# A change to a kernel

A Trainium2 kernel in raw Bass. Each change is traced through the code before it is run; then its result is given, and at the end why.

## The inputs

The reference program's inputs, by name, type and shape:

~~~text
x: float32 [3125, 32]
src: int32 [100000]
dst: int32 [100000]
edge_attr_4: float32 [100000, 4]
L0_gnn_W1: float32 [64, 64]
L0_gnn_b1: float32 [64]
L0_gnn_W2: float32 [64, 128]
L0_gnn_b2: float32 [128]
L0_gnn_W3: float32 [128, 64]
L0_gnn_b3: float32 [64]
L0_gnn_W4: float32 [64, 32]
L0_gnn_b4: float32 [32]
L2_gnn_weight: float32 [32, 32]
L2_gnn_bias: float32 [32]
L3_gnn_Wl1: float32 [32, 256]
L3_gnn_Wr1: float32 [32, 256]
L3_gnn_att1: float32 [8, 32]
L3_gnn_b1: float32 [32]
L3_gnn_g1: float32 [32]
L3_gnn_be1: float32 [32]
L3_gnn_Wl2: float32 [32, 256]
L3_gnn_Wr2: float32 [32, 256]
L3_gnn_att2: float32 [8, 32]
L3_gnn_b2: float32 [32]
L3_gnn_g2: float32 [32]
L3_gnn_be2: float32 [32]
L3_gnn_Wl3: float32 [32, 256]
L3_gnn_Wr3: float32 [32, 256]
L3_gnn_att3: float32 [8, 32]
L3_gnn_b3: float32 [32]
L3_gnn_g3: float32 [32]
L3_gnn_be3: float32 [32]
~~~

## The kernel

This version passes the check below. Parts that the changes do not touch are left out, as marked.

~~~python
from contextlib import ExitStack
import numpy as np
import concourse.bass as bass
from concourse import mybir
ALU = mybir.AluOpType
ACT = mybir.ActivationFunctionType
AX = mybir.AxisListType
F32 = mybir.dt.float32
BF16 = mybir.dt.bfloat16
I32 = mybir.dt.int32
F16 = mybir.dt.float16
P = 128
N = 3125
C = 32
E = 100000
W = -(-N // P)
LAST = N - (W - 1) * P
BLOCK = 256
BLOCKS = -(-E // BLOCK)
STEPS = -(-(BLOCKS + W - 1) // 8) * 8
SLOTS = 2 * STEPS
G = SLOTS // 8
HALF = G // 2
ROWS = 4
NO_NODE = 8191
HID = 64
H = 8
HC = H * C
LAYERS = 3
PIECES = 16
PIECE = 4
CHUNK = PIECES * PIECE
CHUNKS = SLOTS // CHUNK
Q = SLOTS // PIECES
LAG = 10
SPAN = 512
HALF_W = 13
FOLD = SPAN // P
GROUPS = -(-W // FOLD)
DENSE = [g for g in range(G) if 7 * g % 16 >= 9]
PLAIN = [g for g in range(G) if 7 * g % 16 < 9]
ND, NP, NS = len(DENSE), len(PLAIN), 4 * len(DENSE)
ITEMS = [x for i in range(NS) for x in [("dense", i)] + [("plain", p) for p in range(NP * i // NS, NP * (i + 1) // NS)]]
BIG = 1e30
EPS = 1e-5
TAB = C + 3 * C // 2
ZC = HC + H
HK = C + 1
PC = H * HK
# ... lines 50 to 55 stand in the diff
        def sb(name, shape, dt=F32):
            return ctx.enter_context(nc.sbuf_tensor(name, shape, dt))
        def sem(name):
            return ctx.enter_context(nc.semaphore(name))
        ps = ctx.enter_context(nc.psum_tensor("ps", [P, 8, 512], F32))
# ... lines 61 to 63 left out
        r_dram = nc.dram_tensor("r_dram", [STEPS, BLOCK], F16).ap()
        hot_dram = nc.dram_tensor("hot_dram", [G, P, 8 * P], F32).ap()
        X = sb("X", [P, W, C])
        XQ = sb("XQ", [P, QUADS * P])
        T1 = XQ[:, 0:W * C].rearrange("p (w c) -> p w c", c=C)
        T2 = sb("T2", [P, W, C])
        nodecol = sb("nodecol", [P, 12, W])
        acc = sb("acc", [P, W, 272])
        idx = sb("idx", [P, SLOTS], I32)
        dloc = sb("dloc", [P, SLOTS])
# ... lines 74 to 76 left out
        newF = sb("newF", [P, Q, P], BF16)
        newR = sb("newR", [P, Q, P], BF16)
# ... lines 79 to 86 left out
        lanes = sb("lanes", [P, FOLD])
        below = sb("below", [P, 4])
        xT = sb("xT", [P, 2, 512])
        ident = sb("ident", [P, P])
        identb = sb("identb", [P, P], BF16)
        iota = sb("iota", [P, P])
        ones = sb("ones", [P, P])
# ... lines 94 to 104 stand in the diff
        wstk = [sb(f"wstk{l}", [P, 2, C]) for l in range(LAYERS)]
        attblk = [sb(f"attblk{l}", [P, 2, 7 * H]) for l in range(LAYERS)]
        linblk = [sb(f"linblk{l}", [P, 7 * H]) for l in range(LAYERS)]
        attrow = [sb(f"attrow{l}", [P, HC]) for l in range(LAYERS)]
        brow = [sb(f"brow{l}", [P, 3, C]) for l in range(LAYERS)]
        w1less = sb("w1less", [P, HID])
# ... lines 111 to 115 left out
        ahead = sb("ahead", [1, 2, H, PIECES + 1])
        behind = sb("behind", [1, 2, H, PIECES + 1])
# ... lines 118 to 120 left out
        anyF = sb("anyF", [P, CHUNKS])
        anyR = sb("anyR", [P, CHUNKS])
        firsts = sb("firsts", [1, 2, CHUNKS])
# ... lines 124 to 126 left out
        spanhot = sb("spanhot", [P, HALF, GROUPS], BF16)
# ... lines 128 to 131 left out
        lastmask = sb("lastmask", [P, 1])
        empty = sb("empty", [P, W])
# ... lines 134 to 140 stand in the diff
        rest = hotf[:, 4 * W * H:4 * W * H + W * C].rearrange("p (w c) -> p w c", w=W)
        tabf = hotf[:, 0:W * TAB]
        tab = tabf.rearrange("p (w c) -> p w c", w=W)
        tabparts = tabf.bitcast(BF16).rearrange("p (w c) -> p w c", w=W)
        accf = acc[:, :, :].rearrange("p w c -> p (w c)")
# ... lines 146 to 154 left out
        o0, o1, o2 = region0[:, :], region1[:, :], region2[:, :]
# ... lines 156 to 165 left out
        src_a, src_b = nodeslots[:, 0, :], nodeslots[:, 1, :]
        srchot = o1[:, 0:8 * (P + W)].bitcast(BF16).rearrange("p (r j c) -> p r j c", r=2, j=8)
# ... lines 168 to 174 stand in the diff
        d_half = turned[:, 0, :].bitcast(F16).rearrange("p (g r) -> p g r", g=4)
        tab0 = o0[:, 0:W * 48].bitcast(BF16).rearrange("p (w c) -> p w c", w=W)
        cand0 = o0[:, 1200:1200 + GROUPS * C].rearrange("p (g c) -> p g c", g=GROUPS)
        bt0 = [o0[:, 1424 + 2048 * k:1424 + 2048 * (k + 1)].bitcast(BF16).rearrange("p (k n e) -> p k n e", k=FOLD, n=8)
# ... lines 179 to 183 left out
        rline = [o0[:, 512 * k:512 * (k + 1)].bitcast(F16) for k in range(2)]
# ... lines 185 to 193 left out
        IOTA, DEG, GB, DB = 5, 7, 2, (4, 6)
# ... lines 195 to 207 left out
        lg, upto, most_, weight = (o1[:, 4352 + 512 * k:4352 + 512 * (k + 1)] for k in range(4))
# ... lines 209 to 215 left out
        YC = accf[:, 0:QUADS * P]
# ... lines 217 to 237 left out
        flags_copied = sem("flags_copied")
# ... lines 239 to 247 left out
        bt0_made, one0_read, one0_picked, one0_kept = sem("bt0_made"), sem("one0_read"), sem("one0_picked"), sem("one0_kept")
        x0_made, tab0_kept = sem("x0_made"), sem("tab0_kept")
# ... lines 250 to 255 stand in the diff
        rz_made, l_summed, lg_copied = sem("rz_made"), sem("l_summed"), sem("lg_copied")
        heads_made, tails_turned = sem("heads_made"), sem("tails_turned")
# ... lines 258 to 279 left out
        r_in = [sem(f"r_in{b}") for b in range(2)]
        dhot_in = [sem(f"dhot_in{b}") for b in range(2)]
        rows_in4 = [sem(f"rows_in{q}") for q in range(4)]
        bt_made, dense_read, picked_made = sem("bt_made"), sem("dense_read"), sem("picked_made")
# ... lines 284 to 289 left out
        small_asked, small_turned, small_copied = sem("small_asked"), sem("small_turned"), sem("small_copied")
        small_summed = sem("small_summed")
# ... lines 292 to 295 left out
        scaled, norm_turned, x_given, tab_copied = sem("scaled"), sem("norm_turned"), sem("x_given"), sem("tab_copied")
        h3_biased, linked = sem("h3_biased"), sem("linked")
# ... lines 298 to 317 left out
        def pool_attention(pool, l):
            pool.wait_ge(table_stored, 16 * (l + 4))
            for g in range(G):
# ... lines 321 to 324 left out
                for j, s in enumerate(piece_slots(g)[0:8 - g % 2]):
                    pool.indirect_dma_start(
# ... lines 327 to 332 stand in the diff
                if at >= 4:
                    pool.wait_ge(plain_summed, at - 3)
# ... lines 335 to 339 left out
        def _(pool):
            pool.iota(iota[:, :], [[1, P]], 0, 0, allow_small_or_imprecise_dtypes=True).then_inc(consts_made, 1)
            pool.memset(ones[:, :], 1.0).then_inc(consts_made, 1)
            pool.wait_ge(consts_made, 2)
            pool.affine_select(ident[:, :], ones[:, :], [[-1, P]], ALU.is_equal, 0.0, 0, 1).then_inc(consts_made, 1)
            pool.iota(step4, [[P, 4]], 0, 1, allow_small_or_imprecise_dtypes=True
                      ).then_inc(consts_made, 1)
            pool.iota(lastmask[:, :], [[0, 1]], 0, 1, allow_small_or_imprecise_dtypes=True).then_inc(consts_made, 1)
            pool.iota(lane[:, :], [[0, 1]], 0, 1, allow_small_or_imprecise_dtypes=True).then_inc(consts_made, 1)
# ... lines 349 to 415 left out
        def sp_attention(sp, l):
# ... lines 417 to 434 left out
            def numbers_for(c):
# ... lines 436 to 438 left out
                if at >= 2:
                    sp.wait_ge(bt1_made, FOLD * (at - 1))
# ... lines 441 to 448 left out
            for u in range(G + LAG):
                if u % 8 == 5:
                    numbers_for(u // 8 + 2)
                if u + 2 < G:
# ... lines 453 to 467 stand in the diff
        def store_table(sp, n):
            sp.wait_ge(table_ready, n + 1)
            sp.wait_ge(tab_copied, n)
            sp.dma_start(table.rearrange("(w p) c -> p w c", p=P), tab[:, :, :]).then_inc(table_stored, 16)
        weights = [
# ... lines 473 to 484 stand in the diff
            weights += [(wcat[l][k * C:(k + 1) * C, k // 2, 0:HC], (Wl, Wr)[k % 2]) for k in range(4)]
            weights += [(attblk[l][hh * C:(hh + 1) * C, t, 3 * H + 4 * t + hh:3 * H + 4 * t + hh + 1],
                         att[4 * t + hh, :].rearrange("(p a) -> p a", a=1))
                        for t in range(2) for hh in range(4)]
            weights += [(wsum[l][q * C:(q + 1) * C, 0:HC], (Wr, Wl)[q % 2]) for q in range(4)]
            weights += [(attrow[l][:, :], flat.partition_broadcast(P))]
# ... lines 491 to 496 left out
        def _(sp):
# ... lines 498 to 504 left out
            sp.dma_start(X[:, 0:W - 1, :], x[0:(W - 1) * P, :].rearrange("(w p) c -> p w c", p=P)).then_inc(x_in, 16)
            sp.dma_start(X[0:LAST, W - 1, :], x[(W - 1) * P:N, :]).then_inc(x_in, 16)
            sp.wait_ge(weights_zeroed, 2 + 3 * LAYERS)
# ... lines 508 to 511 left out
            for g in range(4):
                ns = min(P, STEPS - P * g)
# ... lines 514 to 521 stand in the diff
                store_table(sp, 3 + l)
                if l == 0:
                    sp.dma_start(x0_dram, X[:, :, :].rearrange("p w c -> p (w c)")).then_inc(x0_stored, 16)
                sp_attention(sp, l)
            sp.wait_ge(x0_stored, 16)
            sp.wait_ge(bt1_made, FOLD * CHUNKS * LAYERS)
            sp.dma_start(T2[:, :, :].rearrange("p w c -> p (w c)"), x0_dram).then_inc(x0_in, 16)
            sp.wait_ge(table_ready, 4 + LAYERS)
            sp.dma_start(out[0:(W - 1) * P, :].rearrange("(w p) c -> p w c", p=P), X[:, 0:W - 1, :]).then_inc(out_stored, 16)
            sp.dma_start(out[(W - 1) * P:N, :], X[0:LAST, W - 1, :]).then_inc(out_stored, 16)
# ... lines 532 to 543 left out
        def act_attention(act, l):
# ... lines 545 to 557 left out
            def weights_of(k):
# ... lines 559 to 561 left out
                to = px[k % 2].rearrange("p (a j) c -> p a j c", a=2)
# ... lines 563 to 567 left out
            for u in range(G + LAG):
# ... lines 569 to 584 left out
                if phase == 1 and 0 <= done < CHUNKS:
                    act.wait_ge(d_made, l * CHUNKS + done + 1)
                    act.activation(weight, weight, ACT.Exp).then_inc(weight_made, 1)
# ... lines 588 to 592 left out
        def act_degree(act):
            for g in range(G):
# ... lines 595 to 597 left out
                for j in range(8):
                    last_ = act.activation(srchot[:, b, j, 0:P], iota[:, :], ACT.Abs, bias=src_b[:, 8 * g + j:8 * g + j + 1])
                last_.then_inc(src_abs, 1)
# ... lines 601 to 611 stand in the diff
            act.activation(tab[:, :, 0:C], (T1[:, :, :] if n < 3 else X[:, :, :]), ACT.Copy).then_inc(tab_copied, 1)
        def act_root(act, n):
            act.wait_ge(root_asked, n + 1)
            act.activation(root[:, 0:powers[n].shape[1]], powers[n], ACT.Sqrt).then_inc(root_done, 1)
        @block.scalar
        def _(act):
# ... lines 618 to 623 left out
            act.wait_ge(weights_zeroed, 2 + 3 * LAYERS)
# ... lines 625 to 627 left out
            for g in range(4):
                ns = min(P, STEPS - P * g)
                act.wait_ge(slots_turned, 4 + g + 1)
                for r, to in enumerate((prevf, nextf)):
                    for hf in range(2):
                        k = 2 * r + hf
                        act.activation(to.rearrange("p (s f) -> p s f", f=2)[:, P * g:P * g + ns, hf],
                                       ps[:, 2 * g + 1, k * P:k * P + ns], ACT.Copy).then_inc(slots_copied, 1)
            act.wait_ge(lasts_found, 1)
            for q in range(PIECE):
                act.activation(spreads[1].rearrange("p (c q) r h -> p c q r h", c=CHUNKS)[:, :, q, :, :],
                               last.rearrange("p (c r q) -> p c q r", c=CHUNKS, r=PIECES)[:, :, q, :].unsqueeze(3).broadcast_to(
                                   [P, CHUNKS, PIECES, H]), ACT.Copy, scale=-BIG).then_inc(lasts_spread, 1)
            for n in range(2 * Q // 4):
                act.wait_ge(flags_turned, n + 1)
                tile = (newF, newR)[n // (Q // 4)]
                k = n % (Q // 4)
# ... lines 645 to 651 stand in the diff
            act_degree(act)
# ... lines 653 to 659 stand in the diff
            for to, of in ((XQ[:, 0:512], ps[:, 2, :]), (XQ[:, 512:768], ps[:, 3, 0:256]), (XQ[0:C, 768:896], ps[0:C, 3, 256:384])):
                act.activation(to, of, ACT.Copy).then_inc(xq_made, 1)
            for l in range(LAYERS):
# ... lines 663 to 667 left out
                for n in range(YT):
                    c = min(4, 2 * W - 4 * n) * P
                    act.wait_ge(y_turned, l * YT + n + 1)
                    act.activation(yT[:, 512 * n:512 * n + c], ps[:, 1 + n % 6, 0:c], ACT.Copy).then_inc(y_copied, 1)
# ... lines 672 to 681 left out
        def pe_pass0(pe):
            def read_one(g):
# ... lines 684 to 687 left out
                for k in range(FOLD):
                    cols = len(range(k, W, FOLD)) * C
# ... lines 690 to 752 left out
        def pe_convolution(pe, pas):
            base, dbase = (pas - 1) * NP, (pas - 1) * ND
# ... lines 755 to 805 left out
            counted = 0
# ... lines 807 to 820 left out
        def pe_attention(pe, l):
# ... lines 822 to 874 left out
            def read_one(g):
# ... lines 876 to 880 left out
                for k in range(FOLD):
                    cols = len(range(k, W, FOLD)) * C
# ... lines 883 to 914 left out
            for u in range(G + LAG):
# ... lines 916 to 945 left out
                if phase == 0 and ends:
                    pe.wait_ge(heads_made, at + 1)
                    for m, col in enumerate((upto[:, 511:512], anyF[:, done:done + 1], most_[:, 0:1],
                                             anyR[:, done:done + 1])):
                        pe.transpose(ps[0:1, MISC, m * P:(m + 1) * P], col, ident[:, :]).then_inc(tails_turned, 1)
# ... lines 951 to 964 left out
                if phase == 1 and ends:
                    pe.wait_ge(lasts_made, at + 1)
# ... lines 967 to 982 stand in the diff
            return ps[q * C:(q + 1) * C, 7 if i < 4 else 0, (i % 4) * P:(i % 4 + 1) * P]
        def pe_attention_out(pe, l):
            def project(i):
                pe.wait_ge(y_copied, l * YT + min(2 * i + 2, YT))
# ... lines 987 to 993 left out
            for n in range(YT):
# ... lines 995 to 1001 left out
                for k in range(4 * n, min(4 * n + 4, 2 * W)):
                    w, t = k // 2, k % 2
                    to = ps[:, 1 + n % 6, (k % 4) * P:(k % 4 + 1) * P]
# ... lines 1005 to 1024 left out
        def _(pe):
# ... lines 1026 to 1041 left out
            for n in range(2 * Q // 4):
                spread = spreads[n // (Q // 4)].rearrange("p q r h -> p q (r h)")
                if n >= 8:
                    pe.wait_ge(flags_copied, n - 7)
                if n == Q // 4:
                    pe.wait_ge(lasts_spread, PIECE)
                for k in range(4):
                    mm = pe.transpose(ps[:, n % 8, k * P:(k + 1) * P], spread[:, 4 * (n % (Q // 4)) + k, :], ident[:, :])
                mm.then_inc(flags_turned, 1)
# ... lines 1051 to 1063 stand in the diff
                mm = pe.transpose(ps[0:k, 2 + i // 4, (i % 4) * P:(i % 4 + 1) * P],
                                  X[:, 4 * i:4 * i + k // C, :].rearrange("p w c -> p (w c)"), ident[:, :])
            mm.then_inc(xq_turned, 1)
            for l in range(LAYERS):
                pe_attention(pe, l)
                pe_attention_out(pe, l)
        def wide(ap, cols):
            return ap.unsqueeze(2).broadcast_to([ap.shape[0], ap.shape[1], cols])
        def down(ap, k):
            return ap.unsqueeze(1).broadcast_to([ap.shape[0], k, ap.shape[1]])
        @block.vector
        def _(v):
            chain = [0]
            def link(ins):
                chain[0] += 1
                ins.then_inc(linked, 1)
                v.wait_ge(linked, chain[0])
            def tt(o, a, b, op):
                link(v.tensor_tensor(o, a, b, op))
            def ts(o, a, s1, s2, op0, op1=ALU.bypass):
                link(v.tensor_scalar(o, a, s1, s2, op0, op1))
            def stt(o, a, s_, b, op0, op1):
                link(v.scalar_tensor_tensor(o, a, s_, b, op0, op1))
            def cp(o, a):
                link(v.tensor_copy(o, a))
# ... lines 1089 to 1100 left out
            def layernorm(of):
                mean, var = nodecol[:, 1, :], nodecol[:, 2, :]
                link(v.tensor_reduce(mean, of, AX.X, ALU.add))
                ts(mean, mean, 1.0 / C, None, ALU.mult)
                tt(T2[:, :, :], of, wide(mean, C), ALU.subtract)
                tt(rest[:, :, :], T2[:, :, :], T2[:, :, :], ALU.mult)
                link(v.tensor_reduce(var, rest[:, :, :], AX.X, ALU.add))
                ts(var, var, 1.0 / C, EPS, ALU.mult, ALU.add)
                rsqrt()
                tt(X[:, :, :], T2[:, :, :], wide(var, C), ALU.mult)
            def give_table(of, first=False):
                hi, mid, lo = (tabparts[:, :, (2 + k) * C:(3 + k) * C] for k in range(3))
                if first:
                    cp(tab[:, :, 0:C], of)
                else:
                    v.sem_inc(x_given, 1)
                cp(hi, of)
                tt(T2[:, :, :], of, hi, ALU.subtract)
                cp(mid, T2[:, :, :])
                tt(lo, T2[:, :, :], mid, ALU.subtract)
                v.sem_inc(table_ready, 1)
            def out_parts():
                return [(slice(0, 16), ps[:, 7, :].rearrange("p (w c) -> p w c", c=C)),
                        (slice(16, W), ps[:, 0, 0:(W - 16) * C].rearrange("p (w c) -> p w c", c=C))]
            for t in [w1[:, :], w2[:, :, :]] + [w[:, :, :] for w in wcat] + [w[:, :, :] for w in attblk] + [w[:, :] for w in linblk]:
                v.memset(t, 0.0).then_inc(weights_zeroed, 1)
            v.memset(dst_i[:, (BLOCKS // P) * BLOCK:], NO_NODE).then_inc(x_zeroed, 1)
            v.memset(X[:, W - 1, :], 0.0).then_inc(x_zeroed, 1)
            v.memset(zeros[:, :], 0.0).then_inc(zeros_made, 1)
# ... lines 1130 to 1132 left out
            ts(win[:, 11, 0:W], iota[:, 0:W], -float(P), 0.5, ALU.mult, ALU.add)
            cp(dst_all, dst_i)
            v.sem_inc(dst_floated, 1)
# ... lines 1136 to 1139 left out
            v.sem_inc(counts_made, 1)
# ... lines 1141 to 1212 left out
            of = prevf.rearrange("p (c r q) -> p c q r", c=CHUNKS, r=PIECES)
            to = spreads[0].rearrange("p (c q) r h -> p c q r h", c=CHUNKS)
# ... lines 1215 to 1271 left out
            def pick0(g):
# ... lines 1273 to 1280 left out
                v.tensor_reduce(one0[:, g % 4, :], cand0.rearrange("p g c -> p c g"), AX.X, ALU.add).then_inc(one0_kept, 1)
            def bias0(g):
# ... lines 1283 to 1285 left out
                v.tensor_tensor(h3[:, :, 0:HID], ps[:, 7, :].rearrange("p (j c) -> p j c", j=8),
                                down(b3row[:, :], 8), ALU.add).then_inc(h3_biased, 1)
                v.wait_ge(h3_biased, g + 1)
                v.tensor_scalar(h3[:, :, 0:HID], h3[:, :, 0:HID], 0.0, None, ALU.max).then_inc(h3_made, 1)
            def add0(g):
# ... lines 1291 to 1293 left out
                for k, w in enumerate(windows):
                    at = acc[:, bass.ds(w, 1), 0:HID + 1].rearrange("p a c -> p (a c)")
# ... lines 1296 to 1301 stand in the diff
                    pairs_code()
                if n == 1:
                    cp(slint, src)
                    ts(slint, slint, 7, None, ALU.arith_shift_right)
                    cp(src_a, slint)
# ... lines 1307 to 1317 left out
                if n == 17:
                    ts(lastmask[:, :], lastmask[:, :], float(LAST), None, ALU.is_lt)
                if 18 <= n < 22:
                    q = n - 18
                    at = slice(q * C, (q + 1) * C)
                    cp(alike[at, :].rearrange("p (k c) -> p k c", k=4), down(ident[at, at], 4))
# ... lines 1324 to 1329 stand in the diff
            pick0(0)
            pick0(1)
            for s in range(G + 2):
# ... lines 1333 to 1341 left out
                    hot0(s)
                if 2 <= s % 8 < 6 and s // 8 + 1 < CHUNKS:
# ... lines 1344 to 1374 stand in the diff
                def add(w, cols, of, made, count):
                    at = acc[:, bass.ds(w, 1), 0:cols].rearrange("p a c -> p (a c)")
                    v.wait_ge(*order[0])
                    v.tensor_tensor(at, at, of, ALU.add).then_inc(made, 1)
                    order[0] = (made, count)
                def stationary(d, k):
                    if d >= dbase + ND:
                        return
                    b = d % 2
                    if k == 0:
                        v.wait_ge(r_in[b], 16 * (d // 2 + 1))
                        if d >= 2:
                            v.wait_ge(dense_read, 4 * (d - 1))
                            v.wait_ge(picked_made, 4 * (d - 1))
                        g = DENSE[d - dbase]
                        link(v.tensor_tensor(gmask[:, b, :, :], wide(grp[:, 8 * g:8 * g + 8], GROUPS),
                                             down(iota[:, 0:GROUPS], 8), ALU.is_equal))
                    v.tensor_scalar(bt[b][:, k, :], rline[b], lanes[:, k:k + 1], None, ALU.is_equal).then_inc(bt_made, 1)
                def pick(i):
                    d, at = dbase + i // 4, 2 * (i % 4)
                    v.wait_ge(dense_read, 4 * dbase + i + 1)
                    v.tensor_tensor(picked[d % 2][:, at:at + 2, :, :],
                                    ps[:, GB + i % 2, 0:2 * GROUPS * C].rearrange("p (j g c) -> p j g c", j=2, g=GROUPS),
                                    gmask[:, d % 2, at:at + 2, :].unsqueeze(3).broadcast_to([P, 2, GROUPS, C]), ALU.mult
                                    ).then_inc(picked_made, 1)
                    v.wait_ge(picked_made, 4 * dbase + i + 1)
                    if d >= 2:
                        v.wait_ge(dense_summed, 4 * (d - 1))
                    v.tensor_reduce(found32[:, d % 2, at:at + 2, :], picked[d % 2][:, at:at + 2, :, :].rearrange(
                        "p j g c -> p j c g"), AX.X, ALU.add).then_inc(found_made, 1)
                windows = {}
                def add_dense(i):
                    if i % 4 == 0:
                        windows["dense"] = found(DENSE[i // 4])
                    v.wait_ge(dense_summed, 4 * dbase + i + 1)
                    add(windows["dense"][i % 4], C, ps[:, DB[i % 2], 0:C], dense_added, 4 * dbase + i + 1)
                def plain_one_hot(p_):
                    if p_ >= NP:
                        return
                    at, g = base + p_, PLAIN[p_]
                    v.tensor_tensor(hotb[:, at % 2, :, :], wide(dloc[:, 8 * g:8 * g + 8], P), down(ps[:, IOTA, 0:P], 8),
                                    ALU.is_equal).then_inc(plain_hot, 1)
                def add_plain(p_):
                    at = base + p_
                    ws = found(PLAIN[p_])
                    v.wait_ge(plain_summed, at + 1)
                    for k, w in enumerate(ws):
                        add(w, 3 * C, ps[:, at % 2, k * 3 * C:(k + 1) * 3 * C], plain_added, 4 * at + k + 1)
                def degree_groups(g):
                    if g >= 2:
# ... lines 1425 to 1469 stand in the diff
            v.wait_ge(degree_summed, 1)
            ts(out_rs, ps[:, 7, 0:W], 1.0, None, ALU.max)
# ... lines 1472 to 1494 stand in the diff
            def stationary_one(l, c, k):
                at = l * CHUNKS + c
                if k == 0:
# ... lines 1498 to 1502 left out
            def pick_one(l, g):
# ... lines 1504 to 1507 left out
                v.tensor_tensor(cand, ps[:, AG, 272:272 + GROUPS * C].rearrange("p (g c) -> p g c", g=GROUPS),
                                wide(spanhot[:, g // 2, :], C), ALU.mult).then_inc(one_picked, 1)
# ... lines 1510 to 1512 left out
            def attention(l):
# ... lines 1514 to 1516 left out
                def weigh(k, side):
# ... lines 1518 to 1523 left out
                    to = px[k % 2][:, 4 * side:4 * side + 4, 0:PC].rearrange("p j (h k) -> p j h k", k=HK)
# ... lines 1525 to 1542 left out
                def exchange(c):
# ... lines 1544 to 1553 left out
                    rows_ = staterow[:, :, :].rearrange("p k (r h) -> p k h r", h=H)
# ... lines 1555 to 1573 left out
                for u in range(8, G + LAG):
# ... lines 1575 to 1586 left out
                    def pick():
                        if u % 2 == 0 and u + 3 < G:
                            pick_one(l, u + 3)
# ... lines 1590 to 1629 left out
            for l in range(LAYERS):
# ... lines 1631 to 1683 left out
                for k, (p_, a, b) in enumerate(sizes):
                    to = YC[0:p_, a:b]
                    of = ps[0:p_, 7 if k == 0 else 0, a % 512:a % 512 + b - a]
# ... lines 1687 to 1720 left out
def kernel(**inputs):
# ... lines 1722 to 1727 left out
    def given(name, a):
        a = _np.ascontiguousarray(a)
        arrays[f"in_{name}"] = a
        return nc.dram_tensor(f"in_{name}", a.shape, _mybir.dt.from_np(a.dtype), kind="ExternalInput").ap()
# ... lines 1732 to 1739 left out
    L0 = [given(f"L0_{k}", inputs[f"L0_gnn_{k}"]) for k in ("W1", "b1", "W2", "b2", "W3", "b3", "W4", "b4")]
    W_gcn, b_gcn = given("W_gcn", inputs["L2_gnn_weight"]), given("b_gcn", inputs["L2_gnn_bias"])
# ... lines 1742 to 1747 left out
~~~

## The check

Each version is built for the chip and then run in the instruction-level simulator with its race detector on. The run must end, and the outputs must be finite and agree with the reference within bounds. A version can fail by a data race, a semaphore race, a deadlock, NaN or inf, wrong values, a read of memory that it has not written, or a refusal by the build. The simulator fills memory that was never written with NaN and refuses most reads of bytes that still belong to an earlier tile. The race detector takes semaphore waits and drains, with what follows from them, as order. Queue order serves between TensorE's matmuls and transposes, except in the row-tile case below; on another engine it does not order a compute instruction's write after an earlier compute instruction's read, whatever the distance. It also counts as data races, when nothing orders them, two engines on one PSUM bank and 32-partition quadrant, reads included; two matmuls from different row tiles of one tiling mode into one bank and quadrant; and two Pool instructions in which different Q7 cores both read or both write the same 16 partitions, the cores being counted from each operand's start partition. A wait on an engine's compute instruction covers its earlier compute instructions. Most reads of SBUF or PSUM bytes last written under another tensor's name are refused, padding included.

## Change 1, to the kernel above

~~~diff
--- before.py
+++ after.py
@@ -50,6 +50,7 @@
 NT = -(-(W * P) // 512)
 YT = -(-2 * W // 4)
 QUADS = -(-W // 4)
+SMALL_COPIES = [[(P, 0, 512), (P, 512, 512), (P, 1024, 512), (HID, 1536, P)], [(P, 0, 512), (P, 512, 2 * P), (C, 768, P)]]
 assert G % 4 == 0 and SLOTS % CHUNK == 0 and Q % 4 == 0 and G == 8 * CHUNKS
 def build(nc, x, edge_blocks, L0, W_gcn, b_gcn, gat, out):
     with ExitStack() as ctx:
@@ -94,11 +95,11 @@
         w1 = sb("w1", [P, P])
         w2 = sb("w2", [P, 2, P])
         w3 = sb("w3", [P, HID])
-        w4 = sb("w4", [HID, C])
+        w4 = sb("w4", [P, C])
         bcol = sb("bcol", [P, 2])
         b3row = sb("b3row", [P, HID])
         b4row = sb("b4row", [P, C])
-        wg = sb("wg", [C, C])
+        wg = sb("wg", [P, C])
         bgrow = sb("bgrow", [P, C])
         wcat = [sb(f"wcat{l}", [P, 2, ZC]) for l in range(LAYERS)]
         wsum = [sb(f"wsum{l}", [P, ZC]) for l in range(LAYERS)]
@@ -134,7 +135,7 @@
         block_no = sb("block_no", [P, 4], I32)
         win = sb("win", [P, 16, W + 1])
         win_i = sb("win_i", [P, 2, W + 1], I32)
-        powers = [nodecol[:, 2, :], nodecol[:, 4, :], nodecol[:, 2, :], nodecol[:, 7, :], nodecol[:, 2, :]] \
+        powers = [nodecol[:, 4, :], nodecol[:, 2, :], nodecol[:, 2, :], nodecol[:, 7, :], nodecol[:, 2, :]] \
             + [bn[:, 1, 0:1]] * LAYERS + [nodecol[:, 2, :]]
         hotf = hot[:, :, :, :].rearrange("p b j n -> p (b j n)")
         selfcol = hotf[:, 0:4 * W * H].rearrange("p (k w h) -> p k w h", k=4, w=W)
@@ -168,7 +169,7 @@
         gone = o2[:, 4 * 1024:4 * 1024 + SLOTS]
         last = o2[:, 4 * 1024 + SLOTS:4 * 1024 + 2 * SLOTS]
         sltmp = xT[:, :, :].rearrange("p a b -> p (a b)")[:, 0:SLOTS]
-        nodeT = o2[0:HID, 0:W * P]
+        nodeT = o2[:, 0:-(-W // 2) * P]
         grp = src
         r_int = T1[:, :, :].rearrange("p w c -> p (w c)")[:, 0:BLOCK].bitcast(I32)
         r_half = turned[:, 1, :].bitcast(F16).rearrange("p (g r) -> p g r", g=4)
@@ -250,6 +251,7 @@
         hot_stored = [sem(f"hot_stored{b}") for b in range(2)]
         hot_in = [sem(f"hot_in{q}") for q in range(2)]
         firsts_made, firsts_spread = sem("firsts_made"), sem("firsts_spread")
+        acc_zeroed = sem("acc_zeroed")
         att_spread = sem("att_spread")
         halves_in = [sem(f"halves_in{b}") for b in range(2)]
         x_made, xt_ready, xs_kept = sem("x_made"), sem("xt_ready"), sem("xs_kept")
@@ -327,6 +329,11 @@
                         rows[:, n % 2, j, :], None, table,
                         bass.IndirectOffsetOnAxis(ap=idx[:, s:s + 1], axis=0)).then_inc(rows_in3[n % 2], 16)
         def pool_convolution(pool, pas):
+            if pas == 1:
+                pool.wait_ge(small_turned, 1)
+            else:
+                pool.wait_ge(x_given, 2)
+            pool.memset(acc[:, :, 0:3 * C], 0.0).then_inc(acc_zeroed, 1)
             pool.wait_ge(table_stored, 16 * (pas + 1))
             for p_, g in enumerate(PLAIN):
                 at = (pas - 1) * NP + p_
@@ -453,15 +460,21 @@
                     rows_for(u + 2)
                 if 0 <= u + 2 - LAG < G:
                     hot_for(u + 2 - LAG)
+        def numbers_of(sp, pas, d):
+            at, g = (pas - 1) * ND + d, DENSE[d]
+            if at == 0:
+                sp.wait_ge(one0_read, G)
+            if at >= 2:
+                sp.wait_ge(bt_made, FOLD * (at - 1))
+            sp.dma_start(rline[at % 2], r_dram[4 * g:4 * g + 4, :].rearrange("a r -> (a r)").partition_broadcast(P)
+                         ).then_inc(r_in[at % 2], 16)
         def sp_convolution(sp, pas):
             sp.wait_ge(table_stored, 16 * (pas + 1))
             for d, g in enumerate(DENSE):
                 at = (pas - 1) * ND + d
                 b = at % 2
-                if at >= 2:
-                    sp.wait_ge(bt_made, FOLD * (at - 1))
-                sp.dma_start(rline[b], r_dram[4 * g:4 * g + 4, :].rearrange("a r -> (a r)").partition_broadcast(P)
-                             ).then_inc(r_in[b], 16)
+                if d >= 2:
+                    numbers_of(sp, pas, d)
                 if at >= 2:
                     sp.wait_ge(dense_summed, 4 * (at - 1))
                 sp.dma_start(dhot[b].rearrange("p j n -> p (j n)"), hot_dram[g, :, :]).then_inc(dhot_in[b], 16)
@@ -473,12 +486,12 @@
             (w1[0:C, 0:HID], L0[0][C:2 * C, :]), (w1[2 * C:3 * C, HID:P], L0[0][C:2 * C, :]),
             (w1[C:2 * C, 0:HID], L0[0][0:C, :]), (w1[3 * C:4 * C, HID:P], L0[0][0:C, :]),
             (w1less[C:2 * C, :], L0[0][C:2 * C, :]), (w1less[3 * C:4 * C, :], L0[0][C:2 * C, :]),
-            (w2[0:HID, 0, :], L0[2]), (w2[HID:P, 1, :], L0[2]), (w3[:, :], L0[4]), (w4[:, :], L0[6]),
+            (w2[0:HID, 0, :], L0[2]), (w2[HID:P, 1, :], L0[2]), (w3[:, :], L0[4]), (w4[0:HID, :], L0[6]), (w4[HID:P, :], L0[6]),
             (bcol[0:HID, 0:1], L0[1].rearrange("(p a) -> p a", a=1)),
             (bcol[HID:P, 0:1], L0[1].rearrange("(p a) -> p a", a=1)),
             (bcol[:, 1:2], L0[3].rearrange("(p a) -> p a", a=1)),
             (b3row[:, :], L0[5].partition_broadcast(P)), (b4row[:, :], L0[7].partition_broadcast(P)),
-            (wg[:, :], W_gcn), (bgrow[:, :], b_gcn.partition_broadcast(P)),
+            *[(wg[q * C:(q + 1) * C, :], W_gcn) for q in range(4)], (bgrow[:, :], b_gcn.partition_broadcast(P)),
         ]
         for l, (Wl, Wr, att, bias, gamma, beta) in enumerate(gat):
             flat = att.rearrange("h c -> (h c)")
@@ -514,8 +527,12 @@
                 sp.dma_start(r_dram[P * g:P * g + ns, :], r_half[0:ns, g, :]).then_inc(r_stored, 16)
                 sp.dma_start(d_dram[P * g:P * g + ns, :], d_half[0:ns, g, :]).then_inc(r_stored, 16)
             sp_pass0(sp)
+            for d in range(2):
+                numbers_of(sp, 1, d)
             store_table(sp, 1)
             sp_convolution(sp, 1)
+            for d in range(2):
+                numbers_of(sp, 2, d)
             store_table(sp, 2)
             sp_convolution(sp, 2)
             for l in range(LAYERS):
@@ -601,11 +618,10 @@
                 act.wait_ge(src_abs, g + 1)
                 act.activation(srchot[:, b, :, 0:P], srchot[:, b, :, 0:P], ACT.Relu, bias=ones[:, 0:1], scale=-1.0
                                ).then_inc(src_hot, 1)
-        def act_small(act, n, rows_, to):
+        def act_small(act, n):
             act.wait_ge(small_turned, n + 1)
-            for k in range(NT):
-                c = min(512, W * P - 512 * k)
-                act.activation(to[0:rows_, 512 * k:512 * k + c], ps[0:rows_, k, 0:c], ACT.Copy
+            for rows_, k, c in SMALL_COPIES[n]:
+                act.activation(nodeT[0:rows_, k:k + c], ps[0:rows_, k // 512, k % 512:k % 512 + c], ACT.Copy
                                ).then_inc(small_copied, 1)
         def act_table(act, n):
             act.wait_ge(x_given, n)
@@ -645,7 +661,7 @@
                 act.activation(tile[:, 4 * k:4 * k + 4, :].rearrange("p g e -> p (g e)"), ps[:, n % 8, :], ACT.Copy
                                ).then_inc(flags_copied, 1)
             act_pass0(act)
-            act_small(act, 0, HID, nodeT)
+            act_small(act, 0)
             for n in range(2):
                 act_root(act, n)
             act_table(act, 1)
@@ -653,7 +669,7 @@
             for n in range(2, 4):
                 act_root(act, n)
             act_table(act, 2)
-            act_small(act, 1, C, nodeT)
+            act_small(act, 1)
             act_root(act, 4)
             act_table(act, 3)
             act.wait_ge(xq_turned, 1)
@@ -967,16 +983,23 @@
                     for m in range(4):
                         mm = pe.transpose(ps[:, MISC, m * P:(m + 1) * P], lasts[:, m * P:(m + 1) * P], ident[:, :])
                     mm.then_inc(lasts_turned, 1)
-        def pe_small(pe, n, src_, cols, weight, at):
+        def pe_small(pe, n):
+            k, weight = ((2, w4), (4, wg))[n]
+            cols = P // k
             pe.wait_ge(small_asked, n + 1)
+            for w in range(0, W, k):
+                m = min(k, W - w)
+                of = acc[:, w:w + m, 0:HID] if n == 0 else T1[:, w:w + m, :].rearrange("p w c -> p (w c)")
+                at = w // k * P
+                mm = pe.transpose(ps[0:m * cols, at // 512, at % 512:at % 512 + P], of, ident[:, :])
+            mm.then_inc(small_turned, 1)
             for w in range(W):
-                mm = pe.transpose(ps[0:cols, w // 4, (w % 4) * P:(w % 4 + 1) * P], src_[:, w, 0:cols], ident[:, :])
-            mm.then_inc(small_turned, 1)
-            pe.wait_ge(small_copied, NT * (n + 1))
-            if weight is not None:
-                for w in range(W):
-                    mm = pe.matmul(out_at(w), at[0:cols, w * P:(w + 1) * P], weight, start=True, stop=True)
-                mm.then_inc(small_summed, 1)
+                at, q = w // k * P, cols * (w % k)
+                copies = 1 + max(i for i, (rows_, a, c) in enumerate(SMALL_COPIES[n]) if a <= at)
+                pe.wait_ge(small_copied, n * len(SMALL_COPIES[0]) + copies)
+                mm = pe.matmul(out_at(w), nodeT[q:q + cols, at:at + P], weight[q:q + cols, :], start=True, stop=True)
+                if w in (15, W - 1):
+                    mm.then_inc(small_summed, 1)
         def out_at(w):
             return ps[:, 7, w * C:(w + 1) * C] if w < 16 else ps[:, 0, (w - 16) * C:(w - 15) * C]
         def quad(i, q):
@@ -1051,13 +1074,13 @@
             pe.wait_ge(flags_copied, 2 * Q // 4)
             pe.wait_ge(weights_made, 1)
             pe_pass0(pe)
-            pe_small(pe, 0, acc, HID, w4[:, :], nodeT)
+            pe_small(pe, 0)
             pe_convolution(pe, 1)
             pe.wait_ge(firsts_made, 1)
             pe.matmul(ps[:, 2, 0:2 * CHUNKS], ones[0:1, :], firsts[:, :, :].rearrange("p a b -> p (a b)"),
                       start=True, stop=True).then_inc(firsts_spread, 1)
             pe_convolution(pe, 2)
-            pe_small(pe, 1, T1, C, wg[:, :], nodeT)
+            pe_small(pe, 1)
             pe.wait_ge(table_ready, 4)
             for i in range(QUADS):
                 k = min(4, W - 4 * i) * C
@@ -1296,6 +1319,9 @@
                     if g + k > 0:
                         v.wait_ge(acc_added, 4 * g + k)
                     v.tensor_tensor(at, at, ps[:, 2, k * (HID + 1):(k + 1) * (HID + 1)], ALU.add).then_inc(acc_added, 1)
+            T2f = T2[:, :, :].rearrange("p w c -> p (w c)")
+            tmp2 = T2f[:, 0:2 * HC].rearrange("p (k c) -> p k c", k=2)
+            tmp = T2f[:, 2 * HC:3 * HC]
             def prepare0(n):
                 slint = last.bitcast(I32)
                 if n == 0:
@@ -1324,6 +1350,35 @@
                 if 22 <= n < 22 + LAYERS:
                     at = attblk[n - 22][:, :, 3 * H:4 * H]
                     ts(at, at, 0.8, None, ALU.mult)
+                if 26 <= n < 26 + 4 * LAYERS:
+                    l, part = (n - 26) // 4, (n - 26) % 4
+                    if part == 0:
+                        stt(tmp2, wcat[l][:, :, 0:HC], 0.2, down(attrow[l][:, :], 2), ALU.mult, ALU.mult)
+                    if part == 1:
+                        for k in range(2):
+                            link(v.tensor_reduce(wcat[l][:, k, HC:ZC], tmp2[:, k, :].rearrange("p (h c) -> p h c", h=H),
+                                                 AX.X, ALU.add))
+                            cp(linblk[l][64 * k:64 * k + 64, 3 * H:4 * H], wcat[l][64 * k:64 * k + 64, k, HC:ZC])
+                    if part == 2:
+                        for k in range(2):
+                            tt(wsum[l][:, 0:HC], wsum[l][:, 0:HC], wcat[l][:, k, 0:HC], ALU.add)
+                    if part == 3:
+                        stt(tmp, wsum[l][:, 0:HC], 0.2, attrow[l][:, :], ALU.mult, ALU.mult)
+                        link(v.tensor_reduce(wsum[l][:, HC:ZC], tmp.rearrange("p (h c) -> p h c", h=H), AX.X, ALU.add))
+                        ts(attrow[l][:, :], attrow[l][:, :], 0.8, None, ALU.mult)
+                if 40 <= n < 40 + CHUNKS:
+                    c = n - 40
+                    for f, to in ((newF, anyF), (newR, anyR)):
+                        link(v.tensor_reduce(to[:, c:c + 1], f[:, 4 * c:4 * c + 4, :].rearrange("p q e -> p (q e)"),
+                                             AX.X, ALU.min))
+                if n == 54:
+                    cp(firsts[:, 0, :], dloc[0:1, :].rearrange("p (c s) -> p c s", c=CHUNKS)[:, :, 0])
+                    ts(firsts[:, 1, :], newF[0:1, :, :].rearrange("p (c q) e -> p c (q e)", c=CHUNKS)[:, :, 0], -1.0, None,
+                       ALU.is_gt)
+                    v.sem_inc(firsts_made, 1)
+                if n == 55:
+                    for t in (ahead, behind):
+                        link(v.memset(t[:, :, :, :], -BIG))
             turned0(0)
             for k in range(FOLD):
                 stationary0(0, k)
@@ -1344,31 +1399,23 @@
                     stationary0(s // 8 + 1, s % 8 - 2)
                 prepare0(s)
             v.wait_ge(acc_added, 4 * G)
-            for b in range(2):
-                v.wait_ge(hot_stored[b], 16 * HALF)
-            v.sem_inc(small_asked, 1)
             count, most, inv, rs, dis, out_rs = (nodecol[:, k, :] for k in (0, 1, 3, 4, 5, 7))
             cp(count, acc[:, :, HID])
+            v.sem_inc(small_asked, 1)
             ts(most, count, 1.0, None, ALU.max)
             link(v.reciprocal(inv, most))
             cp(rs, most)
             ts(empty[:, :], count, 0.0, -BIG, ALU.is_equal, ALU.mult)
-            v.wait_ge(small_summed, 1)
             tt(T1[:, :, :], wide(count, C), down(b4row[:, :], W), ALU.mult)
-            for w, o in out_parts():
-                tt(T1[:, w, :], T1[:, w, :], o, ALU.add)
             tt(T1[:, :, :], T1[:, :, :], wide(inv, C), ALU.mult)
             tt(T1[:, :, :], T1[:, :, :], X[:, :, :], ALU.add)
-            layernorm(T1[:, :, :])
             rsqrt()
             ts(dis, count, 0.0, None, ALU.is_gt)
             tt(dis, dis, rs, ALU.mult)
             summed = acc[:, :, GROUPS * C:(GROUPS + 1) * C]
             def gcn(pas):
                 base, dbase = (pas - 1) * NP, (pas - 1) * ND
-                link(v.memset(acc[:, :, 0:3 * C], 0.0))
-                cp(ps[:, IOTA, 0:P], iota[:, :])
-                order = [(linked, chain[0])]
+                order = [(acc_zeroed, pas)]
                 def found(g):
                     code = v.value_load(packed[0:1, g:g + 1], min_val=0, max_val=(1 << 20) - 1)
                     return [window_of(v, code, k) for k in range(4)]
@@ -1425,45 +1472,45 @@
                         v.wait_ge(degree_step, g - 1)
                     v.tensor_tensor(srchot[:, g % 2, :, P:P + W], wide(src_a[:, 8 * g:8 * g + 8], W),
                                     down(ps[:, IOTA, 0:W], 8), ALU.is_equal).then_inc(grp_hot, 1)
-                if pas == 1:
-                    degree_groups(0)
-                    degree_groups(1)
-                for k in range(FOLD):
-                    stationary(dbase, k)
-                plain_one_hot(0)
-                counted = 2
-                for n, (kind, i) in enumerate(ITEMS):
-                    if kind == "dense":
-                        stationary(dbase + i // 4 + 1, i % 4)
-                        pick(i)
-                        if i > 0:
-                            add_dense(i - 1)
-                    else:
-                        plain_one_hot(i + 1)
-                        add_plain(i)
-                    while pas == 1 and counted < G and (counted - 2) * len(ITEMS) < (n + 1) * G:
-                        degree_groups(counted)
-                        counted += 1
-                add_dense(NS - 1)
-                v.wait_ge(*order[0])
-                link(v.tensor_reduce(summed, acc[:, :, 0:3 * C].rearrange("p w (k c) -> p w c k", k=3), AX.X, ALU.add))
+                def begin():
+                    if pas == 1:
+                        v.wait_ge(small_copied, len(SMALL_COPIES[0]))
+                        cp(ps[:, IOTA, 0:P], iota[:, :])
+                        degree_groups(0)
+                        degree_groups(1)
+                    for k in range(FOLD):
+                        stationary(dbase, k)
+                    plain_one_hot(0)
+                def run():
+                    counted = 2
+                    for n, (kind, i) in enumerate(ITEMS):
+                        if kind == "dense":
+                            stationary(dbase + i // 4 + 1, i % 4)
+                            pick(i)
+                            if i > 0:
+                                add_dense(i - 1)
+                        else:
+                            plain_one_hot(i + 1)
+                            add_plain(i)
+                        while pas == 1 and counted < G and (counted - 2) * len(ITEMS) < (n + 1) * G:
+                            degree_groups(counted)
+                            counted += 1
+                    add_dense(NS - 1)
+                    v.wait_ge(*order[0])
+                    link(v.tensor_reduce(summed, acc[:, :, 0:3 * C].rearrange("p w (k c) -> p w c k", k=3), AX.X, ALU.add))
+                return begin, run
+            begin, run = gcn(1)
+            begin()
+            for k, (w, o) in enumerate(out_parts()):
+                v.wait_ge(small_summed, k + 1)
+                tt(T2[:, w, :], o, wide(inv[:, w], C), ALU.mult)
+            tt(T1[:, :, :], T1[:, :, :], T2[:, :, :], ALU.add)
+            for b in range(2):
+                v.wait_ge(hot_stored[b], 16 * HALF)
+            layernorm(T1[:, :, :])
             tt(T1[:, :, :], X[:, :, :], wide(dis, C), ALU.mult)
             give_table(T1[:, :, :])
-            T2f = T2[:, :, :].rearrange("p w c -> p (w c)")
-            tmp2 = T2f[:, 0:2 * HC].rearrange("p (k c) -> p k c", k=2)
-            tmp = T2f[:, 2 * HC:3 * HC]
-            for l in range(LAYERS):
-                stt(tmp2, wcat[l][:, :, 0:HC], 0.2, down(attrow[l][:, :], 2), ALU.mult, ALU.mult)
-                for k in range(2):
-                    link(v.tensor_reduce(wcat[l][:, k, HC:ZC], tmp2[:, k, :].rearrange("p (h c) -> p h c", h=H),
-                                         AX.X, ALU.add))
-                    cp(linblk[l][64 * k:64 * k + 64, 3 * H:4 * H], wcat[l][64 * k:64 * k + 64, k, HC:ZC])
-                for k in range(2):
-                    tt(wsum[l][:, 0:HC], wsum[l][:, 0:HC], wcat[l][:, k, 0:HC], ALU.add)
-                stt(tmp, wsum[l][:, 0:HC], 0.2, attrow[l][:, :], ALU.mult, ALU.mult)
-                link(v.tensor_reduce(wsum[l][:, HC:ZC], tmp.rearrange("p (h c) -> p h c", h=H), AX.X, ALU.add))
-                ts(attrow[l][:, :], attrow[l][:, :], 0.8, None, ALU.mult)
-            gcn(1)
+            run()
             tt(T1[:, :, :], summed, wide(dis, C), ALU.mult)
             tt(T1[:, :, :], T1[:, :, :], X[:, :, :], ALU.add)
             layernorm(T1[:, :, :])
@@ -1472,23 +1519,16 @@
             rsqrt()
             tt(T1[:, :, :], X[:, :, :], wide(out_rs, C), ALU.mult)
             give_table(T1[:, :, :])
-            v.wait_ge(flags_copied, 2 * Q // 4)
-            for f, to in ((newF, anyF), (newR, anyR)):
-                link(v.tensor_reduce(to[:, :], f[:, :, :].rearrange("p (c q) e -> p c (q e)", c=CHUNKS), AX.X, ALU.min))
-            cp(firsts[:, 0, :], dloc[0:1, :].rearrange("p (c s) -> p c s", c=CHUNKS)[:, :, 0])
-            ts(firsts[:, 1, :], newF[0:1, :, :].rearrange("p (c q) e -> p c (q e)", c=CHUNKS)[:, :, 0], -1.0, None,
-               ALU.is_gt)
-            v.sem_inc(firsts_made, 1)
+            begin, run = gcn(2)
             v.wait_ge(firsts_spread, 1)
             ts(first_hot[:, :], ps[:, 2, 0:CHUNKS], lane[:, 0:1], None, ALU.is_equal)
             cp(first_old[:, :], ps[:, 2, CHUNKS:2 * CHUNKS])
-            for k, t in enumerate((ahead, behind)):
-                link(v.memset(t[:, :, :, :], -BIG))
-            gcn(2)
+            begin()
+            run()
             tt(T1[:, :, :], summed, wide(rs, C), ALU.mult)
             v.sem_inc(small_asked, 1)
-            v.wait_ge(small_summed, 2)
-            for w, o in out_parts():
+            for k, (w, o) in enumerate(out_parts()):
+                v.wait_ge(small_summed, 3 + k)
                 tt(T2[:, w, :], o, down(bgrow[:, :], w.stop - w.start), ALU.add)
             stt(T1[:, :, :], T2[:, :, :], 0.0, X[:, :, :], ALU.max, ALU.add)
             layernorm(T1[:, :, :])
~~~

### Trace

Step 1. Hunks in order.
- `SMALL_COPIES`: a table of (rows, column, width) for two small stages.
- `w4`, `wg` widened to 128 partitions; `powers[0]` and `powers[1]` swapped; `nodeT` becomes `o2[:, 0:-(-W // 2) * P]`.
- `acc_zeroed`: a new semaphore; Pool now zeroes `acc[:, :, 0:3 * C]`.
- `numbers_of`: the first two `rline` loads of each pass are issued before `store_table`.
- Weight DMAs: `w4` loaded at partitions 0 and 64, `wg` at 0, 32, 64, 96.
- `act_small` copies per `SMALL_COPIES`; `pe_small` packs 2 or 4 windows per transpose and multiplies from partition `q`.
- `prepare0` takes over the attention weight work, the `anyF`/`anyR` reductions, `firsts`, and the `ahead`/`behind` memsets.
- `gcn` is split into `begin` and `run`; the `small_asked`, `hot_stored`, `rsqrt` and `layernorm` places move.

Step 2. Numbers. W = 25, LAST = 53, BLOCKS = 391, STEPS = 416, SLOTS = 832, G = 104, CHUNKS = 13, Q = 52, HC = 256, GROUPS = 7. `nodeT` is 13 * 128 = 1664 columns. In stage 0, k = 2 and the blocks start at 0, 128, ..., 1536. The copies cover 0-511, 512-1023, 1024-1535, and 1536-1663 with 64 rows. The last block has m = 1, so 64 rows, which agrees. In stage 1, k = 4 and there are 7 blocks, to 768; copies cover 0-511, 512-767, 768-895 with 32 rows, m = 1 again. Extents agree with what the transposes write.

Step 3. Do the copy waits in `pe_small` cover each read? For w = 0, at = 0 and copies = 1. For w = 16 in stage 0, at = 1024 and copies = 3. For w = 24, at = 1536 and copies = 4. In stage 1 the waits start from `n * len(SMALL_COPIES[0])` = 4: w = 0 needs 5, w = 16 has at = 512 and needs 6, w = 24 needs 7. Bank 0 is rewritten from w = 16, when the copy out of bank 0 is already waited for. The counts close.

Step 4. How are the matmuls placed in the array? `mm = pe.matmul(out_at(w), nodeT[q:q + cols, at:at + P], weight[q:q + cols, :], start=True, stop=True)` with `q = cols * (w % k)`. Stage 0: cols = 64.
- w = 0: q = 0, operands on partitions 0-63, output `ps[:, 7, 0:32]`.
- w = 1: q = 64, operands on partitions 64-127, output `ps[:, 7, 32:64]`.
- w = 15: q = 64, output `ps[:, 7, 480:512]`.
- w = 24: q = 0, output `ps[:, 0, 256:288]`.

The Trainium skill's page on TensorE says that the row of the tile position follows the partition at which the operands start. So even and odd w are K = 64 matmuls on two different row tiles. M is 128, so each writes all four quadrants of bank 7 for w < 16.

Step 5. Does anything order w = 1 after w = 0? Between them stands only `pe.wait_ge(small_copied, ...)`, which asks for 1 copy in both trips and is already met on the second. The matmul of w = 0 increments nothing; only w = 15 and w = 24 do, and the PE waits for neither. Queue order does not serve across row tiles by the check's own words. The PSUM page of the Trainium skill states that two TensorE writes from different row tiles of one tiling mode into one bank and quadrant collide, raising an error or giving silently wrong sums. The old code had `at[0:cols, ...]` with every matmul starting at partition 0, hence one row tile; the change is what brings in the second. This is a PSUM bank conflict on every schedule, at w = 0 against w = 1.

Step 6. Stage 1 repeats it: cols = 32 and q runs 0, 32, 64, 96 over w = 0..3, four row tiles all into bank 7. The same finding, met later.

Step 7. Operands of the transposes. `acc[:, w:w + m, 0:HID]` stays three-dimensional, [128, 2, 64], as its rows are 272 apart. The later dims are element steps inside a partition, so the operand is legal on the hardware; how the builder checks its shape is not printed. The count, 128, equals the output's partitions. No fault shown.

Step 8. Pool's zeroing of `acc`. For pass 1 it waits `small_turned` 1, after all stage 0 transposes; Vector's `cp(count, acc[:, :, HID])` is linked before `small_asked`, on which those transposes depend. Columns 0-95 hold both, and both reads are ordered. For pass 2, `x_given` 2 comes from the second non-first `give_table`, after the pass 1 reduction of `acc`, which is linked. Vector's first add waits `(acc_zeroed, pas)`. This closes.

Step 9. `powers`: the first `rsqrt()` now follows `cp(rs, most)`, column 4, and the second is in `layernorm`, column 2. That matches the swapped list.

Step 10. `prepare0` reads `newF` from n = 40 without the removed `v.wait_ge(flags_copied, 2 * Q // 4)`. The PE executes that same wait before `pe_pass0`, and by s = 40 Vector has waited on results of pass 0 matmuls, so order follows transitively. The trips 26-37, 40-52, 54, 55 all lie under 106. `tmp` ends at column 768 of 800 in `T2`.

Step 11. Bank 7 in pass 1. `begin()` gives `grp_hot` for two degree groups before Vector reads the stage 0 results through `out_parts()`, and the degree sum is read from `ps[:, 7, 0:W]`. Whether the PE may write it that early depends on waits of `pe_convolution` that are left out; it stays open. Likewise whether bank 5 keeps its iota into pass 2, as `cp(ps[:, IOTA, 0:P], ...)` now runs only in pass 1.

Step 12. Deadlock: PE transposes need `small_asked`, ACT copies need `small_turned`, and Vector's `begin()` waits for 4 copies, none of which wait on Vector again. `numbers_of(sp, 1, d)` waits `one0_read` G, raised in pass 0. No cycle is seen.

Step 13. Weighing. The row-tile conflict in the first two stage 0 matmuls is certain and unconditional. The open points of step 11 would come later and are also races. A build refusal over the three-dimensional transpose operand is only a small possibility. The forecast is a data race: a PSUM bank conflict between matmuls of different row tiles in bank 7.

Verdict before the run: it fails with a data race (chance of passing: 5 in 100).

### Result

The version was refused by the build.

~~~text
AssertionError: matmul: the stationary operand (lhsT) lowers to [[6800, 128], [272, 2], [1, 64]], which must be a [K, M] pattern with exactly one free dimension (got 3 dims including the partition dim); slice or rearrange lhsT so its free dims merge (the compiler back end: "RHS AP can only have one free dimension")
  line 1785, in kernel: build(nc, x, edge_blocks, L0, W_gcn, b_gcn, gat, out)
  line 1047, in build: @block.tensor
  line 1077, in _: pe_small(pe, 0)
  line 994, in pe_small: mm = pe.transpose(ps[0:m * cols, at // 512, at % 512:at % 512 + P], of, ident[:, :])
~~~

## Trying a fix

The message gives the operand as 128 partitions, then two steps of 272 and 64 of 1. That is `acc[:, w:w + m, 0:HID]` at w = 0: `acc` rows are 272 wide, so two windows of 64 columns cannot merge, and the stationary operand of the transpose may have one free dimension. The packed stage 0 branch of `pe_small` set it off; `T1` rows touch and do merge. Each window has to be its own operand, sent to output partitions 0 or 64, which leaves `nodeT` packed without a staging copy. Steps 4 to 6 of the trace found a second fault that the refusal hides: the matmuls then start at partition 0 or 64, or at 0, 32, 64, 96, and share banks 7 and 0. Each bank therefore has to take one row tile at a time, with the PE waiting for its completion before the next tile.

~~~diff
--- before.py
+++ after.py
@@ -990,15 +990,25 @@
             for w in range(0, W, k):
                 m = min(k, W - w)
-                of = acc[:, w:w + m, 0:HID] if n == 0 else T1[:, w:w + m, :].rearrange("p w c -> p (w c)")
                 at = w // k * P
-                mm = pe.transpose(ps[0:m * cols, at // 512, at % 512:at % 512 + P], of, ident[:, :])
+                if n == 0:
+                    parts = [(j * cols, cols, acc[:, w + j, 0:HID]) for j in range(m)]
+                else:
+                    parts = [(0, m * cols, T1[:, w:w + m, :].rearrange("p w c -> p (w c)"))]
+                for lo, size, of in parts:
+                    mm = pe.transpose(ps[lo:lo + size, at // 512, at % 512:at % 512 + P], of, ident[:, :])
             mm.then_inc(small_turned, 1)
-            for w in range(W):
-                at, q = w // k * P, cols * (w % k)
-                copies = 1 + max(i for i, (rows_, a, c) in enumerate(SMALL_COPIES[n]) if a <= at)
-                pe.wait_ge(small_copied, n * len(SMALL_COPIES[0]) + copies)
-                mm = pe.matmul(out_at(w), nodeT[q:q + cols, at:at + P], weight[q:q + cols, :], start=True, stop=True)
-                if w in (15, W - 1):
+            done = 4 * n
+            for part in (range(0, 16), range(16, W)):
+                for r in range(k):
+                    q = cols * r
+                    for w in part[r::k]:
+                        at = w // k * P
+                        copies = 1 + max(i for i, (rows_, a, c) in enumerate(SMALL_COPIES[n]) if a <= at)
+                        pe.wait_ge(small_copied, n * len(SMALL_COPIES[0]) + copies)
+                        mm = pe.matmul(out_at(w), nodeT[q:q + cols, at:at + P], weight[q:q + cols, :],
+                                       start=True, stop=True)
                     mm.then_inc(small_summed, 1)
+                    done += 1
+                    pe.wait_ge(small_summed, done)
         def out_at(w):
             return ps[:, 7, w * C:(w + 1) * C] if w < 16 else ps[:, 0, (w - 16) * C:(w - 15) * C]
@@ -1503,5 +1513,5 @@
             begin()
             for k, (w, o) in enumerate(out_parts()):
-                v.wait_ge(small_summed, k + 1)
+                v.wait_ge(small_summed, 2 * (k + 1))
                 tt(T2[:, w, :], o, wide(inv[:, w], C), ALU.mult)
             tt(T1[:, :, :], T1[:, :, :], T2[:, :, :], ALU.add)
@@ -1529,5 +1539,5 @@
             v.sem_inc(small_asked, 1)
             for k, (w, o) in enumerate(out_parts()):
-                v.wait_ge(small_summed, 3 + k)
+                v.wait_ge(small_summed, 4 * (k + 2))
                 tt(T2[:, w, :], o, down(bgrow[:, :], w.stop - w.start), ALU.add)
             stt(T1[:, :, :], T2[:, :, :], 0.0, X[:, :, :], ALU.max, ALU.add)
~~~

Every stage 0 operand now has one free dimension, and the two halves use different column tiles of one row tile. Each bank changes row tile only after a completed group. Stage 0 makes 2 increments per bank, so Vector waits for 2 and 4; stage 1 makes 4 per bank, so it waits for 8 and 12. The main risk is another hidden fault: early degree matmuls in bank 7, or a region overlap in left-out lines. That keeps the odds moderate. Chance of passing: 66 in 100.

The patched version was refused by the build.

~~~text
DOES NOT COMPILE: (Matmult: I-60308)Source Kernel "kernel:"File "kernel.py",line 998 [INTERNAL_ERROR] [NCC_IBIR151] PSUM partition on transpose matrix multiplication outputs must be 0, got partition 64 instead!
[cut]
~~~

### A second try, on top of the first

The run shows that the first fault is gone: the single-window operands passed the check that refused before, and the patch fell short in where it sent them. The rest of the message is cut, but its first line names a transpose whose PSUM output starts at partition 64. That is the new `pe.transpose(ps[lo:lo + size, ...])` at `lo` = 64, which the loop over `parts` issues for each odd window of stage 0, since `cols` is 64 and `j` is 1. As the message puts it, the rule concerns transposes; `quad` likely gives plain matmuls their outputs at partitions `q * C`. A matmul computes `lhsT.T @ rhs`, so one with the window as stationary operand and `ident` as moving operand gives the same turned block and may start at partition 64. Stage 1 and the even windows start at 0 and can stay transposes.

~~~diff
--- before.py
+++ after.py
@@ -996,5 +996,9 @@
                     parts = [(0, m * cols, T1[:, w:w + m, :].rearrange("p w c -> p (w c)"))]
                 for lo, size, of in parts:
-                    mm = pe.transpose(ps[lo:lo + size, at // 512, at % 512:at % 512 + P], of, ident[:, :])
+                    to = ps[lo:lo + size, at // 512, at % 512:at % 512 + P]
+                    if lo == 0:
+                        mm = pe.transpose(to, of, ident[:, :])
+                    else:
+                        mm = pe.matmul(to, of, ident[:, :], start=True, stop=True)
             mm.then_inc(small_turned, 1)
             done = 4 * n
~~~

Every remaining transpose in `pe_small` starts at PSUM partition 0. The odd windows go through a matmul with `ident`, whose products are the value once and zeros otherwise, so the block is turned as before provided `acc` is finite in all 128 rows. Its start clears bits only in quadrants 2 and 3. Operands at partition 96 in stage 1, and the left-out waits before the degree matmuls in bank 7, are the risks that remain. Chance of passing: 68 in 100.

The patched version passed the check.

The patched version builds and passes in the simulator; it was not run on a chip. Its copies and `nodeT` stay packed in stage 0, but each window there again takes a transpose or matmul of its own. The patch cures the refused operands. It gives up overlap between row tiles within a bank. The wait after a bank's last group orders more than the finding asks for, because the next group writes the other bank or the stage ends. No run tested the grouping alone, so it does not prove that the earlier order raced.

## Why change 1 failed

The deciding rule comes from the first message: a stationary operand has one free dimension, so several windows may share one only where their dims merge: with adjacent columns, the window step equals the columns taken, or each window gives a single column. The old code was protected by `src_[:, w, 0:cols]`, a single window. Stage 1 keeps its packing because `T1` has windows of exactly C columns.

The second message adds the rule for the output: a float32 transpose, as here, must write from PSUM partition 0. The old `ps[0:cols, ...]` always did, and so did change 1 with `ps[0:m * cols, ...]`; only the first try broke this rule. A plain matmul against `ident` is free of that rule, as the passing run shows.

On a chip. The build refuses this version, so no program exists and nothing reaches a chip.

The trace in hindsight. Step 7 went wrong. It gave `[128, 2, 64]` with rows 272 apart, said "so the operand is legal on the hardware" because later dims are element steps within a partition, left open how the builder checks the shape, and closed with "No fault shown." That SBUF rule says where the elements lie, not how many free dims TensorE's stationary operand may have. The printed contrast was a warning: stage 1 flattens with `.rearrange("p w c -> p (w c)")`, which `acc[:, w:w + m, 0:HID]` cannot do, since 64 of 272 columns leave a gap. Step 13 did keep a refusal over this operand, but only as "a small possibility". It also said that the open points of step 11 "are also races", which nothing printed supported: the patches leave the order in `begin()` and the single pass 1 write of the iota as they were, and the last version passed. The lines that order them are left out.

Steps 4 to 6 describe a likely second fault that no run isolated: matmuls from different row tiles write one bank, and none waits for the one before it. The patched version does not have it, because the PE waits for each group before it starts the next. A build refusal comes before any race, so the ranking had to settle operand legality first.

To carry over. When a change packs several windows into one transpose or matmul, lower the stationary operand by hand to step and count pairs, and check that its free dims merge into one before looking at races.
